# Last round of the projection stage: sharing the bf16 splitting between GpSimd and VectorE, and an earlier store of the values

A Trainium2 kernel in raw Bass, reviewed for correctness before it was run.

## The reference

~~~python
import numpy as np
import jax
import jax.numpy as jnp
def _softmax(x, axis=-1):
    return jax.nn.softmax(x, axis=axis)
def _gelu(x):
    return jax.nn.gelu(x, approximate=True)
def _silu(x):
    return jax.nn.silu(x)
def _sigmoid(x):
    return jax.nn.sigmoid(x)
def _layernorm(x, axis=-1, eps=1e-05):
    m = jnp.mean(x, axis=axis, keepdims=True)
    v = jnp.var(x, axis=axis, keepdims=True)
    return (x - m) / jnp.sqrt(v + eps)
def _scatter_add(tgt, idx, src, axis=0):
    return tgt.at[idx].add(src)
def _segment_sum(src, seg, n):
    return jax.ops.segment_sum(src, seg, n)
kernel_name = 'mk_macaron_d1_jaxref_r4_429858'
def setup_inputs(seed: int=0):
    np.random.seed(seed)
    _w = jnp.asarray
    def _L0_attn_setup():
        import jax, jax.numpy as jnp
        import numpy as np
        def _sin_rpe(Lq, d_model, dtype):
            inv_freq = 1.0 / 10000.0 ** (jnp.arange(0, d_model, 2, dtype=jnp.float32) / d_model)
            pos = jnp.arange(-(Lq - 1), Lq, dtype=jnp.float32)
            ang = pos[:, None] * inv_freq[None, :]
            emb = jnp.zeros((2 * Lq - 1, d_model), dtype=jnp.float32)
            emb = emb.at[:, 0::2].set(jnp.sin(ang)).at[:, 1::2].set(jnp.cos(ang))
            return emb.astype(dtype)
        def _rel_shift(x):
            B, H, Lq, Lr = x.shape
            xp = jnp.concatenate([jnp.zeros((B, H, Lq, 1), x.dtype), x], axis=-1)
            xp = xp.reshape(B, H, Lr + 1, Lq)
            return xp[:, :, 1:].reshape(B, H, Lq, Lr)[..., Lr - Lq:]
        key = jax.random.key(seed)
        ks = jax.random.split(key, 7)
        B, Lq, D, H = (1, 512, 256, 16)
        d_head = D // H
        s = 0.02
        return {'w': jax.random.normal(ks[0], (B, Lq, D), jnp.float32), 'Wq': jax.random.normal(ks[1], (D, D), jnp.float32) * s, 'Wk': jax.random.normal(ks[2], (D, D), jnp.float32) * s, 'Wv': jax.random.normal(ks[3], (D, D), jnp.float32) * s, 'Wr': jax.random.normal(ks[4], (D, D), jnp.float32) * s, 'u_bias': jax.random.normal(ks[5], (H, d_head), jnp.float32) * 0.02, 'v_bias': jax.random.normal(ks[6], (H, d_head), jnp.float32) * 0.02}
    _L0_attn_in = _L0_attn_setup()
    def _L0_ffn_setup():
        import jax, jax.numpy as jnp
        import numpy as np
        TOP_K = 2
        key = jax.random.key(seed)
        k1, k2, k3, k4 = jax.random.split(key, 4)
        B_, S, D = (4, 2048, 256)
        E, R = (8, 16)
        x = jax.random.normal(k1, (B_, S, D), dtype=jnp.float32)
        Wg = jax.random.normal(k2, (D, E), dtype=jnp.float32) * 0.02
        A = jax.random.normal(k3, (E, D, R), dtype=jnp.float32) * 0.02
        Bm = jax.random.normal(k4, (E, R, D), dtype=jnp.float32) * 0.02
        return {'x': x, 'Wg': Wg, 'A': A, 'B': Bm}
    _L0_ffn_in = _L0_ffn_setup()
    _d = {'L0_attn_w': _L0_attn_in['w'], 'L0_attn_Wq': _L0_attn_in['Wq'], 'L0_attn_Wk': _L0_attn_in['Wk'], 'L0_attn_Wv': _L0_attn_in['Wv'], 'L0_attn_Wr': _L0_attn_in['Wr'], 'L0_attn_u_bias': _L0_attn_in['u_bias'], 'L0_attn_v_bias': _L0_attn_in['v_bias'], 'L0_ffn_Wg': _L0_ffn_in['Wg'], 'L0_ffn_A': _L0_ffn_in['A'], 'L0_ffn_B': _L0_ffn_in['B']}
    _x0 = _d['L0_attn_w']
    _d['L0_attn_w'] = jax.random.normal(jax.random.fold_in(jax.random.key(seed), 1), (2, 2048, 256), dtype=_x0.dtype)
    del _x0
    return _d
def reference(L0_attn_w, L0_attn_Wq, L0_attn_Wk, L0_attn_Wv, L0_attn_Wr, L0_attn_u_bias, L0_attn_v_bias, L0_ffn_Wg, L0_ffn_A, L0_ffn_B):
    def _L0_attn_ref(w, Wq, Wk, Wv, Wr, u_bias, v_bias):
        import jax, jax.numpy as jnp
        import numpy as np
        def _sin_rpe(Lq, d_model, dtype):
            inv_freq = 1.0 / 10000.0 ** (jnp.arange(0, d_model, 2, dtype=jnp.float32) / d_model)
            pos = jnp.arange(-(Lq - 1), Lq, dtype=jnp.float32)
            ang = pos[:, None] * inv_freq[None, :]
            emb = jnp.zeros((2 * Lq - 1, d_model), dtype=jnp.float32)
            emb = emb.at[:, 0::2].set(jnp.sin(ang)).at[:, 1::2].set(jnp.cos(ang))
            return emb.astype(dtype)
        def _rel_shift(x):
            B, H, Lq, Lr = x.shape
            xp = jnp.concatenate([jnp.zeros((B, H, Lq, 1), x.dtype), x], axis=-1)
            xp = xp.reshape(B, H, Lr + 1, Lq)
            return xp[:, :, 1:].reshape(B, H, Lq, Lr)[..., Lr - Lq:]
        B, Lq, D = w.shape
        H, d_head = u_bias.shape
        scale = 1.0 / np.sqrt(d_head).astype(np.float32)
        r = _sin_rpe(Lq, D, w.dtype)
        q = (w @ Wq.T).reshape(B, Lq, H, d_head).transpose(0, 2, 1, 3)
        k = (w @ Wk.T).reshape(B, Lq, H, d_head).transpose(0, 2, 1, 3)
        v = (w @ Wv.T).reshape(B, Lq, H, d_head).transpose(0, 2, 1, 3)
        rp = (r @ Wr.T).reshape(2 * Lq - 1, H, d_head).transpose(1, 0, 2)
        AC = jnp.einsum('bhid,bhjd->bhij', q + u_bias[None, :, None, :], k)
        BD = jnp.einsum('bhid,hjd->bhij', q + v_bias[None, :, None, :], rp)
        BD = _rel_shift(BD)
        attn = jax.nn.softmax((AC + BD) * scale, axis=-1)
        out = jnp.einsum('bhij,bhjd->bhid', attn, v)
        return out.transpose(0, 2, 1, 3).reshape(B, Lq, D)
    def _L0_ffn_ref(x, Wg, A, B):
        import jax, jax.numpy as jnp
        import numpy as np
        TOP_K = 2
        D = x.shape[-1]
        E = Wg.shape[-1]
        xs = x.reshape(-1, D)
        gate_logits = xs @ Wg
        topw, sel = jax.lax.top_k(gate_logits, TOP_K)
        topw = jax.nn.softmax(topw.astype(jnp.float32), axis=-1).astype(x.dtype)
        cw = jnp.sum(jax.nn.one_hot(sel, E, dtype=x.dtype) * topw[..., None], axis=1)
        h = jnp.einsum('td,edr->ter', xs, A)
        hw = h * cw[..., None]
        out = jnp.einsum('ter,erd->td', hw, B)
        return out.reshape(x.shape)
    x = L0_attn_w
    x = x + 0.5 * _L0_ffn_ref(_layernorm(x, axis=-1), L0_ffn_Wg, L0_ffn_A, L0_ffn_B)
    x = x + _L0_attn_ref(_layernorm(x, axis=-1), L0_attn_Wq, L0_attn_Wk, L0_attn_Wv, L0_attn_Wr, L0_attn_u_bias, L0_attn_v_bias)
    x = x + 0.5 * _L0_ffn_ref(_layernorm(x, axis=-1), L0_ffn_Wg, L0_ffn_A, L0_ffn_B)
    return x
_drawn_inputs = setup_inputs
def setup_inputs(seed=0):
    import zlib
    import numpy as np
    out = dict(_drawn_inputs(seed))
    spreads = {}
    factors = {'L0_attn_Wq': 8.0,
     'L0_attn_Wk': 8.0,
     'L0_attn_Wv': 7.583,
     'L0_attn_Wr': 8.0,
     'L0_attn_u_bias': 8.0,
     'L0_attn_v_bias': 8.0,
     'L0_ffn_Wg': 3.617,
     'L0_ffn_A': 3.114,
     'L0_ffn_B': 3.123}
    for name, (base, spread) in spreads.items():
        noise = np.random.default_rng([zlib.crc32(name.encode()), seed]).standard_normal(out[name].shape)
        drawn = base * np.exp(spread * noise) if base else spread * noise
        out[name] = jnp.asarray(drawn.astype(out[name].dtype))
    for name, factor in factors.items():
        out[name] = (out[name] * factor).astype(out[name].dtype)
    return out
~~~

## The kernel before

This version passed the check below.

Parts that the change does not touch are left out, as marked.

~~~python
from contextlib import ExitStack
import concourse.bass as bass
from concourse import mybir
ALU = mybir.AluOpType
ACT = mybir.ActivationFunctionType
AX = mybir.AxisListType
F32 = mybir.dt.float32
BF16 = mybir.dt.bfloat16
U32 = mybir.dt.uint32
P = 128
Q_PARTS = (0, 0, 0, 1, 1, 2)
EPS = 1e-5
def build_program(nc, x, wq_t, wk_t, wv_t, wr_t, u_bias, bias_blocks, w_in, w_out, pos_t, ident, fold, iota, out):
    NB, L, D = x.shape
    E = iota.shape[2]
    ER = w_out.shape[0]
    R = ER // E
    H, DH = 16, D // 16
    KT = D // P
    NI = L // P
    NPOS = 2 * L
    WIN = L + P
    TG = 4
    GT = TG * P
    GB = L // GT
    NG = NB * GB
    HEADS = NB * H
    STACK = len(Q_PARTS) * DH
    VW = DH + 1
    SCALE = float(DH) ** -0.5
    NEG = -3.0e38
    BANK = 512
    assert (P, D, DH, KT, ER) == (128, 256, 16, 2, 128)
    ctx = ExitStack()
    with ctx:
        def sb(name, shape, dt=F32):
            return ctx.enter_context(nc.sbuf_tensor(name, shape, dt))
        def sem(name):
            return ctx.enter_context(nc.semaphore(name))
        def banks(c, tag):
            return [c.enter_context(nc.psum_tensor(f"bank{i}_{tag}", [P, BANK], F32)) for i in range(8)]
        qu_parts = nc.dram_tensor("qu_parts", (3, HEADS * DH, L), BF16, kind="Internal").ap()
        k_parts = nc.dram_tensor("k_parts", (3, HEADS * DH, L), BF16, kind="Internal").ap()
        pos_parts = nc.dram_tensor("pos_parts", (3, H * DH, NPOS), BF16, kind="Internal").ap()
        pos_bias_parts = nc.dram_tensor("pos_bias_parts", (3, H, NPOS), BF16, kind="Internal").ap()
        v_heads = nc.dram_tensor("v_heads", (HEADS, P, NI * VW), F32, kind="Internal").ap()
        x_one = nc.dram_tensor("x_one", (NB, L, D), F32, kind="Internal").ap()
        attended = nc.dram_tensor("attended", (HEADS, P, NI * DH), F32, kind="Internal").ap()
# ... lines 49 to 56 left out
        NORM_STEPS = 2 * TG + 1
        FFN_STEPS = NORM_STEPS + 3 * TG + 7
        LANES = 2
        NPAIR = GB // LANES
# ... lines 61 to 65 left out
        def ffn_buffers(c, banks_of_lane, tag):
            def s(name, shape, dt=F32):
                return c.enter_context(nc.sbuf_tensor(f"{name}_{tag}", shape, dt))
# ... lines 69 to 77 left out
        def ffn_sems(tag):
            names = ("var", "rooted", "normed", "norm_tp", "norm_t", "hidden", "diff", "exp", "gated", "gated_tp", "gated_t",
                     "ffn", "chain", "y")
            return {n: sem(f"{n}_{tag}") for n in names}
        def wait_apart(eng, semaphore, count):
            eng.wait_ge(semaphore, count)
            eng.nop(nofuse=True)
        def layer_norm(dve, B, S, base, no, tile, normed):
            chain = S["chain"]
# ... lines 87 to 99 left out
            for t in range(TG):
                dve.tensor_scalar(by_head(B["norm"][:, t, :]), tile(t), B["mean_var"][:, t, 0:1],
                                  B["rstd"][:, t:t + 1], ALU.subtract, ALU.mult).then_inc(normed, 1)
        def pairs(one_bank, width):
            return one_bank[:, 0:2 * width].rearrange("p (t c) -> p t c", t=2)
# ... lines 105 to 107 left out
        def ffn_dve(dve, B, S, g, base, no, tile, y_tile, y_free=None):
# ... lines 109 to 122 left out
            dve.wait_ge(chain, n + TG)
            dve.tensor_tensor(B["diff"][:, :], B["top"][:, :, 1], B["top"][:, :, 0], ALU.subtract)\
               .then_inc(S["diff"], 1)
            for t in range(TG):
# ... lines 127 to 208 left out
        FT, RING = 4, 6
        GQ = FT * P
        QW = GQ + 16
        RUNS = ((0, 3), (3, 2), (5, 1))
        NLOAD = 16 * len(RUNS)
        def first_of_head(name, shape, dt=BF16):
            return ctx.enter_context(nc.sbuf_tensor(name, shape, dt))
        q = [first_of_head(f"q{i}", [STACK + 3, QW]) for i in range(RING)]
        vs = [first_of_head("vs0", [P, NI, VW], F32)]
        ks = [first_of_head("ks0", [STACK, L])]
        pos = [first_of_head("pos0", [STACK + 3, NPOS])]
# ... lines 220 to 224 left out
        def load_same(sp, dst, src, row, lo, n, loaded):
            for first, count in RUNS:
                part = Q_PARTS[first]
                sp.dma_start(dst[first * DH:(first + count) * DH, 0:n],
                             src[part:part + 1, bass.ds(row, DH), lo:lo + n].rearrange("s r n -> r s n")
                             .to_broadcast([DH, count, n]))\
                    .then_inc(loaded, 16)
# ... lines 232 to 238 left out
        def load_values(sp, dst, head, loaded):
            sp.dma_start(dst[:, :, :].rearrange("p t w -> p (t w)"),
                         v_heads[bass.ds(head, 1), :, :].rearrange("o p n -> p (o n)")).then_inc(loaded, 16)
        with ExitStack() as c1:
            def s1(name, shape, dt=F32):
                return c1.enter_context(nc.sbuf_tensor(name, shape, dt))
# ... lines 245 to 248 left out
            QB = 32
            blocks_sb = s1("blocks_sb", [P, 2, KT, QB])
            pos_sb = s1("pos_sb", [P, 2, KT, BANK])
            NPJ = 2 * KT
            NSPLIT = 2 * KT
            NPC = NPOS // BANK
            PER_BANK = P // QB
            ROUNDS = NG // LANES
            bank = banks(c1, "one")
            LB, LS = [], []
            for lane in range(LANES):
                tag = f"one{lane}"
                second = dict(norm=s1(f"normed2_{lane}", [P, TG, D]), norm_t=s1(f"normed2_t{lane}", [P, KT, GT]),
                              stats=s1(f"stats2_{lane}", [P, TG, 6]), mean_var=s1(f"mean_var2_{lane}", [P, TG, 2]),
                              rstd=s1(f"rstd2_{lane}", [P, TG]), var=s1(f"var2_{lane}", [P, TG]),
                              root=s1(f"root2_{lane}", [P, TG]), bank=bank[4 + 2 * lane:6 + 2 * lane])
                LB.append(dict(ffn_buffers(c1, two_banks(bank, lane), tag), second=second,
                               x_one=[s1(f"x_one_sb{lane}_{u}", [P, TG, D]) for u in range(2)],
                               v=s1(f"v_sb{lane}", [P, H, TG, VW]), proj=s1(f"proj{lane}", [P, NPJ, BANK]),
                               part=s1(f"part{lane}", [P, NSPLIT, 3, BANK], BF16),
                               rest=s1(f"rest{lane}", [P, NSPLIT, BANK])))
                names = ("normed2", "norm2_tp", "norm2_t", "projected", "proj_out", "v_projected", "v_out",
                         "part1", "rest1", "part2", "part3", "v_padded", "v_stored", "x_one_stored")
                LS.append(dict(ffn_sems(tag), **{n: sem(f"{n}_{lane}") for n in names},
                               second={n: sem(f"{n}2_{lane}") for n in ("chain", "var", "rooted")},
                               stored=[sem(f"stored{i}_{lane}") for i in range(NSPLIT)]))
            x_loaded = [sem(f"x_loaded{b}") for b in range(NB)]
            pos_loaded = [sem(f"pos_loaded{i}") for i in range(2)]
            blocks_ready, biased = sem("blocks_ready"), sem("biased")
            block = c1.enter_context(nc.Block())
            assert LANES == KT
            def chunks_in(slot):
                return len(range(slot, NPC, NSPLIT)) + (PER_BANK if slot == NPC % NSPLIT else 0)
            SPLIT_AT = 6
            SPLITS = list(range(SPLIT_AT, SPLIT_AT + NSPLIT))
            SLOTS = 18
            POS_SLOTS = (0, 0, 0, 0, 4, 8, 11, 14, 17)
            def pos_bank(m):
                return bank[4 + m]
            def bias_bank(lane):
                return bank[6 + lane]
            def by_round(first, first_slots, second, second_slots, positions):
                for i in range(ROUNDS + 1):
                    both = [(second_slots, second(lane, i - 1)) for lane in range(LANES)] if i else []
                    if i < ROUNDS:
                        both += [(first_slots, first(lane, i)) for lane in range(LANES)]
                    for slot in range(SLOTS):
                        if i == 0:
                            for c, at in enumerate(POS_SLOTS):
                                if at == slot:
                                    positions(c)
                        for slots, lane in both:
                            if slot in slots:
                                next(lane, "ended")
            def batch_and_group(lane, i):
                return i // NPAIR, i % NPAIR * LANES + lane
            @block.sync
            def _(sp):
                def load_pos(c):
                    sp.dma_start(pos_sb[:, c % 2],
                                 pos_t[:, c * BANK:(c + 1) * BANK].rearrange("(k p) n -> p k n", p=P))\
                        .then_inc(pos_loaded[c % 2], 16)
                def store_pos(c):
                    for m, (B, S) in enumerate(zip(LB, LS)):
                        sp.wait_ge(S["part3"], c + 1)
                        sp.dma_start(pos_parts[:, m * P:(m + 1) * P, c * BANK:(c + 1) * BANK].rearrange("s r n -> r s n"),
                                     B["part"][:, c % NSPLIT]).then_inc(S["stored"][c % NSPLIT], 16)
                def store_pos_bias():
                    for lane, (B, S) in enumerate(zip(LB, LS)):
                        sp.wait_ge(S["part3"], NPC + 1)
                        for i in range(PER_BANK):
                            first = (lane * PER_BANK + i) * BANK
                            sp.dma_start(pos_bias_parts[:, :, first:first + BANK].rearrange("s h n -> h s n"),
                                         B["part"][i * QB:i * QB + H, NPC % NSPLIT])\
                                .then_inc(S["stored"][NPC % NSPLIT], 16)
                sp.dma_start(wr_sb[:, :, :], wr_t.rearrange("(k p) n -> p k n", p=P)).then_inc(w_loaded, 16)
                load_pos(0)
                load_pos(1)
                for dst, src in ((w_in_sb, w_in), (wq_sb, wq_t), (wk_sb, wk_t), (wv_sb, wv_t)):
                    sp.dma_start(dst[:, :, :], src.rearrange("(k p) n -> p k n", p=P)).then_inc(w_loaded, 16)
                for dst, src in ((w_out_sb, w_out), (ident_sb, ident), (fold_sb, fold), (iota_sb, iota)):
                    sp.dma_start(dst.ap(), src).then_inc(w_loaded, 16)
                sp.dma_start(blocks_sb[:, :, :, :], bias_blocks.rearrange("p (i k h) -> p i k h", i=2, k=KT))\
                    .then_inc(w_loaded, 16)
                with nc.allow_non_contiguous_dma(reason="256 biases"):
                    sp.dma_start(bias_sb[:, :], u_bias.rearrange("(k p) -> p k", p=P)).then_inc(w_loaded, 16)
                def load_x(b):
                    sp.dma_start(x_all[:, b * NI:(b + 1) * NI, :], x[b].rearrange("(n p) d -> p n d", p=P))\
                      .then_inc(x_loaded[b], 16)
                for S in LS:
                    for s in S["stored"] + [S["v_stored"], S["x_one_stored"]]:
                        sp.sem_inc(s, 16)
                def positions(c):
                    if 1 < c < NPC:
                        for S in LS:
                            sp.wait_ge(S["projected"], c - 1)
                        load_pos(c)
                    if c < NB:
                        load_x(c)
                    if c:
                        store_pos(c - 1)
                    if c == NPC:
                        store_pos_bias()
                def first(lane, i):
                    B, S = LB[lane], LS[lane]
                    b, q = batch_and_group(lane, i)
                    sp.wait_ge(S["y"], (i + 1) * TG)
                    sp.dma_start(token_tiles(x_one)[:, (b * GB + q) * TG:(b * GB + q + 1) * TG, :],
                                 B["x_one"][i % 2][:, :, :]).then_inc(S["x_one_stored"], 16)
                    yield
                def second(lane, i):
                    B, S = LB[lane], LS[lane]
                    b, q = batch_and_group(lane, i)
                    if lane == 0 and i == ROUNDS - 1:
                        load_first_head()
                    for j in range(NSPLIT):
                        sp.wait_ge(S["part3"], i * NSPLIT + (NPC + 1 + j + 1))
                        dst = (qu_parts, k_parts)[j // KT]
                        row = b * (H * DH) + (j % KT) * P
                        sp.dma_start(dst[:, row:row + P, q * GT:(q + 1) * GT].rearrange("s r n -> r s n"), B["part"][:, j])\
                          .then_inc(S["stored"][j], 16)
                        yield
                    sp.wait_ge(S["v_out"], (i + 1) * TG)
                    sp.dma_start(v_heads[b * H:(b + 1) * H, :, q * (TG * VW):(q + 1) * (TG * VW)]
                                 .rearrange("h p n -> p h n"),
                                 B["v"][:, :, :, :].rearrange("p h t w -> p h (t w)")).then_inc(S["v_stored"], 16)
                def load_first_head():
                    for S in LS:
                        for j in range(NSPLIT):
                            sp.wait_ge(S["stored"][j], 16 * (1 + ROUNDS // NB + chunks_in(j)))
                        sp.wait_ge(S["v_stored"], 16 * (1 + ROUNDS // NB))
                    sp.wait_ge(q_padded, 2 * RING)
                    load_apart(sp, pos[0], pos_parts, 0, NPOS, head_pos_loaded[0], RUNS)
                    load_head_bias(sp, pos[0], 0, head_pos_loaded[0])
                    load_same(sp, q[0], qu_parts, 0, 0, QW, q_loaded[0])
                    load_apart(sp, ks[0], k_parts, 0, L, ks_loaded[0], RUNS)
                    for j in range(1, FT):
                        load_same(sp, q[j], qu_parts, 0, j * GQ, GQ if j == FT - 1 else QW, q_loaded[j])
                    load_values(sp, vs[0], 0, vs_loaded[0])
                by_round(first, [SLOTS - 1], second, SPLITS + [SPLIT_AT + NSPLIT], positions)
                for S in LS:
                    for j in range(NSPLIT):
                        sp.wait_ge(S["stored"][j], 16 * (1 + ROUNDS + chunks_in(j)))
                    sp.wait_ge(S["v_stored"], 16 * (1 + ROUNDS))
                    sp.wait_ge(S["x_one_stored"], 16 * (1 + ROUNDS))
            @block.tensor
            def _(pe):
                def project_bias(c):
                    lane, i = c // PER_BANK, c % PER_BANK
                    for m, (B, S) in enumerate(zip(LB, LS)):
                        pe.wait_ge(S["proj_out"], c + 1)
                        last = pe.matmul(bias_bank(lane)[i * QB:(i + 1) * QB, :], lhsT=blocks_sb[:, 1, m, :],
                                         rhs=B["proj"][:, c % NPJ, :], start=(m == 0), stop=(m == KT - 1))
# ... lines 402 to 404 left out
                def positions(c):
                    if c == NPC:
                        project_bias(c - 1)
                        return
# ... lines 409 to 418 left out
                def first(lane, i):
                    B, S = LB[lane], LS[lane]
# ... lines 421 to 423 left out
                def second(lane, i):
                    B, S = LB[lane]["second"], LS[lane]
                    pe.wait_ge(S["normed2"], (i + 1) * TG)
                    if i:
                        pe.wait_ge(S["v_out"], i * TG)
                    else:
                        for other in LS:
                            pe.wait_ge(other["proj_out"], NPC)
                            pe.wait_ge(other["rest1"], NPC + 1)
                    transpose_normed(pe, B, S["norm2_tp"])
                    yield
                    pe.wait_ge(S["norm2_t"], (i + 1) * KT)
                    for j in range(NPJ):
                        w_sb, m = (wq_sb, wk_sb)[j // KT], j % KT
                        if j >= 2:
                            pe.wait_ge(S["proj_out"], i * NPJ + (NPC + j - 1))
                        for kt in range(KT):
                            last = pe.matmul(B["bank"][j % 2][:, :], lhsT=w_sb[:, kt, m * P:(m + 1) * P],
# ... lines 442 to 446 left out
                    for h in range(2):
                        pe.wait_ge(S["proj_out"], i * NPJ + (NPC + 2 + h + 1))
                        for t in (2 * h, 2 * h + 1):
                            for kt in range(KT):
# ... lines 451 to 456 left out
            def _(act):
# ... lines 458 to 460 left out
                def positions(c):
                    for m, (B, S) in enumerate(zip(LB, LS)):
                        if c < NPC:
                            act.wait_ge(S["projected"], c + 1)
                            if c >= NPJ:
                                act.wait_ge(S["rest1"], c - NPJ + 1)
                                act.wait_ge(biased, c - NPJ + 1)
                            act.copy(B["proj"][:, c % NPJ, :], pos_bank(m)[:, :]).then_inc(S["proj_out"], 1)
                            act.wait_ge(S["proj_out"], c + 1)
                            whole = B["proj"][:, c % NPJ, :]
                        else:
                            act.wait_ge(biased, (m + 1) * PER_BANK)
                            whole = bias_bank(m)[:, :]
                        act.wait_ge(S["stored"][c % NSPLIT], 16 * (c // NSPLIT + 1))
                        act.activation(B["part"][:, c % NSPLIT, 0, :], whole, ACT.Identity,
                                       scale=-1.0, bias=0.0).then_inc(S["part1"], 1)
                def first(lane, i):
                    yield from ffn_act(act, LB[lane], LS[lane], i, i + 1)
                def second(lane, i):
                    B, S = LB[lane], LS[lane]
# ... lines 481 to 487 left out
                    def project_out(j):
                        act.wait_ge(S["projected"], i * NPJ + (NPC + j + 1))
                        act.copy(B["proj"][:, j, :], two["bank"][j % 2][:, :]).then_inc(S["proj_out"], 1)
                    def part_1(j):
                        act.wait_ge(S["proj_out"], i * NPJ + (NPC + j + 1))
                        act.wait_ge(S["stored"][j], 16 * (i + 1 + chunks_in(j)))
                        act.activation(B["part"][:, j, 0, :], B["proj"][:, j, :], ACT.Identity,
                                       scale=1.0 if j < KT else -1.0, bias=bias_sb[:, j:j + 1] if j < KT else 0.0)\
                            .then_inc(S["part1"], 1)
                    act.wait_ge(S["rest1"], i * NSPLIT + NPC + 1)
                    if i == 0:
                        act.wait_ge(biased, NPC)
                    project_out(0)
                    project_out(1)
# ... lines 502 to 512 left out
                    for t in range(TG):
                        act.wait_ge(S["v_projected"], 2 * i + (t // 2 + 1))
                        if t == 0:
                            act.wait_ge(S["v_stored"], 16 * (i + 1))
                        act.copy(B["v"][:, :, t, 0:DH], by_head(pairs(two["bank"][t // 2], D)[:, t % 2, :]))\
                           .then_inc(S["v_out"], 1)
                by_round(first, [1, 4, 8, 15], second, [1, 4, 5] + SPLITS + [SPLIT_AT + NSPLIT], positions)
            @block.vector
            def _(dve):
                def rest_1(B, S, number, slot, p, by, op):
                    dve.wait_ge(S["part1"], number + 1)
                    whole = B["proj"][:, p, :] if p is not None else bias_bank(LS.index(S))[:, :]
                    dve.scalar_tensor_tensor(B["rest"][:, slot, :], whole, by, B["part"][:, slot, 0, :],
                                             op, ALU.subtract).then_inc(S["rest1"], 1)
                for i in range(RING):
                    dve.memset(q[i][0:STACK, GQ:QW], 0.0).then_inc(q_padded, 1)
                    dve.memset(q[i][STACK:STACK + 3, :], 1.0).then_inc(q_padded, 1)
                dve.wait_ge(w_loaded, 16 * 11)
                dve.tensor_tensor(blocks_sb[:, 1, :, :], blocks_sb[:, 1, :, :], blocks_sb[:, 0, :, :], ALU.subtract)\
                   .then_inc(blocks_ready, 1)
                def positions(c):
                    for B, S in zip(LB, LS):
                        if c >= NSPLIT:
                            dve.wait_ge(S["part3"], c - NSPLIT + 1)
                        rest_1(B, S, c, c % NSPLIT, c % NPJ if c < NPC else None, -1.0, ALU.mult)
                def first(lane, i):
                    B, S = LB[lane], LS[lane]
                    b, q = batch_and_group(lane, i)
                    dve.wait_ge(x_loaded[b], 16)
                    yield from ffn_dve(dve, B, S, i, i * FFN_STEPS, i + 1,
                                       lambda t: by_head(x_all[:, b * NI + q * TG + t, :]),
                                       lambda t: by_head(B["x_one"][i % 2][:, t, :]), S["x_one_stored"])
                def second(lane, i):
                    B, S = LB[lane], LS[lane]
                    wait_apart(dve, S["y"], (i + 1) * TG)
                    yield from layer_norm(dve, B["second"], S["second"], i * NORM_STEPS, i + 1,
                                          lambda t: by_head(B["x_one"][i % 2][:, t, :]), S["normed2"])
                    yield
                    for j in range(NSPLIT):
                        dve.wait_ge(S["part3"], i * NSPLIT + (NPC + 1 + j - (NSPLIT - 1)) if i else NPC + 1)
                        rest_1(B, S, i * NSPLIT + (NPC + 1 + j), j, j,
                               bias_sb[:, j:j + 1] if j < KT else -1.0, ALU.add if j < KT else ALU.mult)
                        yield
                by_round(first, list(range(4)) + list(range(5, 15)) + [SLOTS - 1], second, list(range(4)) + SPLITS,
                         positions)
            @block.gpsimd
            def _(pool):
                for B, S in zip(LB, LS):
                    pool.memset(B["v"][:, :, :, DH:VW], 1.0).then_inc(S["v_padded"], 1)
                def parts_2_and_3(B, S, number, slot):
                    wait_apart(pool, S["rest1"], number + 1)
                    pool.tensor_copy(B["part"][:, slot, 1, :], B["rest"][:, slot, :]).then_inc(S["part2"], 1)
                    pool.wait_ge(S["part2"], number + 1)
                    pool.tensor_tensor(B["part"][:, slot, 2, :], B["rest"][:, slot, :], B["part"][:, slot, 1, :],
                                       ALU.subtract).then_inc(S["part3"], 1)
                for c in range(NPC + 1):
                    for B, S in zip(LB, LS):
                        parts_2_and_3(B, S, c, c % NSPLIT)
                for i in range(ROUNDS):
                    for j in range(NSPLIT):
                        for B, S in zip(LB, LS):
                            parts_2_and_3(B, S, i * NSPLIT + (NPC + 1 + j), j)
        QUAD, SRC = 32, 2
        MWIN = L + QUAD
        to_move = sb("to_move", [P, SRC * FT, MWIN])
        to_move_runs = to_move[:, :, :].rearrange("p t w -> p (t w)")
        x_again = to_move_runs[:, 0:NB * NI * D].rearrange("p (n d) -> p n d", d=D)
        attended_sb = to_move_runs[:, NB * NI * D:2 * NB * NI * D].rearrange("p (h t d) -> p h t d", h=HEADS, t=NI)
        x_again_loaded = [sem(f"x_one_loaded{b}") for b in range(NB)]
        assert 2 * NB * NI * D <= SRC * FT * MWIN and HEADS * NI * DH == NB * NI * D
        with ExitStack() as c2:
            def s2(name, shape, dt=F32):
                return c2.enter_context(nc.sbuf_tensor(name, shape, dt))
            def ps2(name, width):
                return c2.enter_context(nc.psum_tensor(name, [P, width], F32))
            CLUSTER = 4
            MOVE_ORDER = [CLUSTER * c + i for i in range(CLUSTER) for c in range(QUAD // CLUSTER)]
            DST, HALVES = 3, 2
            NK, NH = L // BANK, 2
            HALF = L // NH
            TILES, GROUPS = HEADS * NI, HEADS * NI // FT
            ITEMS = FT * NK + 1
            NT = 12 * NI
            FIRST, STEPS = 4, 2
            PAIR = NB * NI
            POS_AHEAD, AC_AHEAD = 11, 2
            PSL = 4
            assert FIRST + STEPS * NT < TILES - 3 * NI // 2 and NT % (FT * DST) == 0 and NT % (FT * RING) == 0 and NT % (2 * PAIR) == 0
            low = s2("low", [P, 16, NH])
            score = s2("score", [P, DST * FT, MWIN])
            ks.append(s2("ks1", [STACK, L], BF16))
            pos.append(s2("pos1", [STACK + 3, NPOS], BF16))
            vs.append(s2("vs1", [P, NI, VW]))
            prob_t = s2("prob_t", [P, PSL, BANK])
            acc_sb = s2("acc_sb", [P, FT * P])
            rden = s2("rden", [P, FT])
            head_out = s2("head_out", [P, 2, NI, DH])
            POS = [ps2(f"pos_bank{i}", BANK) for i in range(3)]
            AC = ps2("ac_bank", HALF)
            PT = [ps2(f"pt_bank{i}", BANK) for i in range(2)]
            ACC = ps2("acc_bank", FT * P)
# ... lines 614 to 622 left out
            block = c2.enter_context(nc.Block())
            def tile_steps(eng, body, past):
                for k in range(FIRST):
                    body(0, k)
                with eng.Fori(0, STEPS) as step:
                    for k in range(FIRST, FIRST + NT):
                        body(step, k)
# ... lines 630 to 643 left out
            def use_of_two(step, n, per_step):
                return step * (per_step // 2) + n // 2
            def wait_copied(eng, step, k, c):
                done, names = (copied_act, BY_ACT) if (k % FT, c) in BY_ACT else (copied, BY_DVE)
                eng.wait_ge(done, group(step, k // FT) * len(names) + (names.index((k % FT, c)) + 1))
            def use_of_dst(step, j):
                return step * (NT // FT // DST) + j // DST
            def slot(k):
                return k % (DST * FT)
            MADE_AT = (range(0), range(0, 6), range(6, 12), range(12, ITEMS))
            FOLD_AT = MADE_AT[0].stop
            ACT_COPIES = ((1, 3), (), (3,), (3,))
            COPIES = [(k, c) for k in range(FT) for c in range(NK)]
            BY_ACT = [(k, c) for k, c in COPIES if c in ACT_COPIES[k]]
            BY_DVE = [(k, c) for k, c in COPIES if c not in ACT_COPIES[k]]
# ... lines 659 to 662 left out
            def made_at(k, h):
                items = MADE_AT[k % FT]
                middle = (items.start + items.stop) // 2
                return range(items.start, middle) if h == 0 else range(middle, items.stop)
            RUN = FT * MWIN - QUAD
            score_runs = score[:, :, :].rearrange("p t w -> p (t w)")
            @block.gpsimd
            def _(pool):
                def move(step, j):
                    wait_apart(pool, pos_out, group(step, j) * ITEMS + ITEMS)
                    if there(step, FT * (j - DST)):
                        wait_apart(pool, turned, tile(step, FT * (j - DST + 1)) * NK)
                    src, dst = j % SRC * FT, j % DST * FT
                    first = src * MWIN + QUAD - 1
                    for s in MOVE_ORDER:
                        pool.dma_start(score_runs[s::QUAD, dst * MWIN:dst * MWIN + RUN],
                                       to_move_runs[s::QUAD, first - s:first - s + RUN]).then_inc(moved[j % DST], 16)
                for j in range(DST):
                    move(0, j)
                with pool.Fori(0, STEPS) as step:
                    for j in range(DST, DST + NT // FT):
                        move(step, j)
# ... lines 685 to 687 left out
            def _(sp):
                def head(step, h):
                    return h % NB * H + step * (NT // PAIR) + h // NB
                def load_q(step, j):
                    load_same(sp, q[j % RING], qu_parts, head(step, j // FT) * DH, j % FT * GQ,
                              GQ if j % FT == FT - 1 else QW, q_loaded[j % RING])
                def load_ks(step, h, runs):
                    load_apart(sp, ks[h % 2], k_parts, head(step, h) * DH, L, ks_loaded[h % 2], runs)
# ... lines 696 to 704 left out
                POS_RUN_AT = (4, 7, 10)
                KS_FIRST, KS_RUN_AT, VS_AT = 13, (0, 2, 5), 9
# ... lines 707 to 710 left out
                def body(step, k):
                    if isinstance(step, int) and tile(step, k) == TILES - 4:
                        load_stage_two()
                    j = k // FT + RING - 1
                    if k % FT == 1 and group_there(step, j):
                        if k >= FT:
                            contents_made(step, k - 2)
                        load_q(step, j)
                    pair = k // PAIR + 1
                    if k % PAIR in POS_RUN_AT and there(step, pair * PAIR):
                        if k % PAIR == POS_RUN_AT[0]:
                            positions_made(step, k + POS_AHEAD)
# ... lines 723 to 726 left out
                    h = (k + NI - KS_FIRST) // NI + 1
                    if at in KS_RUN_AT and h > 1 and head_there(step, h):
                        if at == 0:
                            contents_made(step, k + AC_AHEAD)
                        load_ks(step, h, [RUNS[KS_RUN_AT.index(at)]])
                    h = k // NI + 1
                    if k % NI == VS_AT and head_there(step, h):
                        wait_apart(sp, weighed, tile(step, k) * NK)
                        load_vs(step, h)
                    h = (k - 3) // NI - 1
                    if k % NI == 3 and head_there(step, h):
                        wait_apart(sp, fin_used, group(step, (h + 1) * FT))
                        store(step, h)
# ... lines 740 to 759 left out
            def _(pe):
# ... lines 761 to 773 left out
                def positions(step, j, m):
                    number = group(step, j) * ITEMS + m
                    k, c = j * FT + m // NK, m % NK
                    if m == 0:
                        pe.wait_ge(q_loaded[j % RING], use_of_q(step, j) * NLOAD + NLOAD)
                    if m == 0 and k % PAIR == 0:
                        pe.wait_ge(pos_loaded[k // PAIR % 2], use_of_two(step, k // PAIR, NT // PAIR) * (NLOAD + 16) + (NLOAD + 16))
                    if m == FOLD_AT + 2:
# ... lines 782 to 784 left out
                    elif m == FOLD_AT or m == FOLD_AT + 1:
                        if j or not isinstance(step, int):
                            pe.wait_ge(pos_out, number - 1)
                    elif j or m > 2 or not isinstance(step, int):
                        pe.wait_ge(pos_out, number - 2)
                    if m < ITEMS - 1:
                        last = quads(ring(m), 0, step, k, c * BANK, BANK)
                    else:
                        for f in range(FT):
                            last = quads(ring(m), f * QUAD, step, j * FT + f, L, QUAD)
                    last.then_inc(pos_full, 1)
                def fold(step, k):
                    j = fold_no(k)
                    pe.wait_ge(acc_out, group(step, j) + 1)
                    if there(step, k + 1 + POS_AHEAD):
                        pe.wait_ge(pos_out, group(step, (k + 1 + POS_AHEAD) // FT) * ITEMS + (FOLD_AT - 2))
                    else:
                        pe.wait_ge(pos_out, GROUPS * ITEMS)
                        pe.wait_ge(fin_used, group(step, j))
                    for f in range(FT):
                        last = pe.matmul(POS[FOLD_AT % 3][:, f * VW:(f + 1) * VW],
                                         lhsT=acc_sb[:, f * P:(f + 1) * P], rhs=fold_sb[:, 0:VW], start=True, stop=True)
                    last.then_inc(fin_full, 1)
# ... lines 808 to 923 left out
            def _(dve):
                def add(step, k, h):
# ... lines 926 to 931 left out
                    dve.tensor_tensor_reduce(cols, AC[:, :], cols, SCALE,
                                             low[:, slot(k), h - 1:h] if h else -NEG, ALU.add, ALU.min,
                                             low[:, slot(k), h:h + 1]).then_inc(added, 1)
                def copy(step, k, c):
                    dve.wait_ge(turned, tile(step, k) * NK + (c + 1))
# ... lines 937 to 967 left out
        with ExitStack() as c3:
            def s3(name, shape):
                return c3.enter_context(nc.sbuf_tensor(name, shape, F32))
            LANES2 = GB
            bank = banks(c3, "two")
            LB = [dict(ffn_buffers(c3, two_banks(bank, lane), f"two{lane}"), y=s3(f"y_sb{lane}", [P, TG, D]))
                  for lane in range(LANES2)]
            GROUPS_DONE = NB * NPAIR
            LS = [dict(LS[lane] if lane < LANES else ffn_sems(f"two{lane}"), y_stored=sem(f"y_stored{lane}"),
# ... lines 977 to 984 left out
            LN_STEPS, FFN_TO_GATED = 5, 10
# ... lines 986 to 1032 left out
            def _(dve):
                def group(lane, b):
                    B, S = LB2[b][lane], LS2[b][lane]
# ... lines 1036 to 1073 left out
def kernel(**inputs):
# ... lines 1075 to 1082 left out
    fold = np.tile(np.eye(32, dtype=np.float32), (4, 1))
# ... lines 1084 to 1095 left out
    args = {n: nc.dram_tensor(n, a.shape, mybir.dt.from_np(a.dtype), kind="ExternalInput").ap()
            for n, a in arrays.items()}
    out = nc.dram_tensor("out", x.shape, F32, kind="ExternalOutput").ap()
# ... lines 1099 to 1102 left out
~~~

## The change

In the last round of the first stage no feed-forward work is left, so VectorE has spare time while GpSimd must split the projections of both lanes. The change makes `parts_2_and_3` take an engine and has VectorE split lane 1's four projections itself in that round, while GpSimd keeps lane 0. It also issues the last round's value store before the key stores, so that the store overlaps the remaining splits. All earlier rounds keep their order.

~~~diff
--- before.py
+++ after.py
@@ -301,8 +301,14 @@
                             if slot in slots:
                                 next(lane, "ended")
             def batch_and_group(lane, i):
                 return i // NPAIR, i % NPAIR * LANES + lane
+            def parts_2_and_3(eng, B, S, number, slot):
+                wait_apart(eng, S["rest1"], number + 1)
+                eng.tensor_copy(B["part"][:, slot, 1, :], B["rest"][:, slot, :]).then_inc(S["part2"], 1)
+                eng.wait_ge(S["part2"], number + 1)
+                eng.tensor_tensor(B["part"][:, slot, 2, :], B["rest"][:, slot, :], B["part"][:, slot, 1, :],
+                                  ALU.subtract).then_inc(S["part3"], 1)
             @block.sync
             def _(sp):
                 def load_pos(c):
                     sp.dma_start(pos_sb[:, c % 2],
@@ -348,8 +354,13 @@
                     if c:
                         store_pos(c - 1)
                     if c == NPC:
                         store_pos_bias()
+                def store_values(B, S, i, b, q):
+                    sp.wait_ge(S["v_out"], (i + 1) * TG)
+                    sp.dma_start(v_heads[b * H:(b + 1) * H, :, q * (TG * VW):(q + 1) * (TG * VW)]
+                                 .rearrange("h p n -> p h n"),
+                                 B["v"][:, :, :, :].rearrange("p h t w -> p h (t w)")).then_inc(S["v_stored"], 16)
                 def first(lane, i):
                     B, S = LB[lane], LS[lane]
                     b, q = batch_and_group(lane, i)
                     sp.wait_ge(S["y"], (i + 1) * TG)
@@ -361,18 +372,18 @@
                     b, q = batch_and_group(lane, i)
                     if lane == 0 and i == ROUNDS - 1:
                         load_first_head()
                     for j in range(NSPLIT):
+                        if j == KT and i == ROUNDS - 1:
+                            store_values(B, S, i, b, q)
                         sp.wait_ge(S["part3"], i * NSPLIT + (NPC + 1 + j + 1))
                         dst = (qu_parts, k_parts)[j // KT]
                         row = b * (H * DH) + (j % KT) * P
                         sp.dma_start(dst[:, row:row + P, q * GT:(q + 1) * GT].rearrange("s r n -> r s n"), B["part"][:, j])\
                           .then_inc(S["stored"][j], 16)
                         yield
-                    sp.wait_ge(S["v_out"], (i + 1) * TG)
-                    sp.dma_start(v_heads[b * H:(b + 1) * H, :, q * (TG * VW):(q + 1) * (TG * VW)]
-                                 .rearrange("h p n -> p h n"),
-                                 B["v"][:, :, :, :].rearrange("p h t w -> p h (t w)")).then_inc(S["v_stored"], 16)
+                    if i < ROUNDS - 1:
+                        store_values(B, S, i, b, q)
                 def load_first_head():
                     for S in LS:
                         for j in range(NSPLIT):
                             sp.wait_ge(S["stored"][j], 16 * (1 + ROUNDS // NB + chunks_in(j)))
@@ -551,28 +562,24 @@
                     for j in range(NSPLIT):
                         dve.wait_ge(S["part3"], i * NSPLIT + (NPC + 1 + j - (NSPLIT - 1)) if i else NPC + 1)
                         rest_1(B, S, i * NSPLIT + (NPC + 1 + j), j, j,
                                bias_sb[:, j:j + 1] if j < KT else -1.0, ALU.add if j < KT else ALU.mult)
+                        if lane == LANES - 1 and i == ROUNDS - 1:
+                            parts_2_and_3(dve, B, S, i * NSPLIT + (NPC + 1 + j), j)
                         yield
                 by_round(first, list(range(4)) + list(range(5, 15)) + [SLOTS - 1], second, list(range(4)) + SPLITS,
                          positions)
             @block.gpsimd
             def _(pool):
                 for B, S in zip(LB, LS):
                     pool.memset(B["v"][:, :, :, DH:VW], 1.0).then_inc(S["v_padded"], 1)
-                def parts_2_and_3(B, S, number, slot):
-                    wait_apart(pool, S["rest1"], number + 1)
-                    pool.tensor_copy(B["part"][:, slot, 1, :], B["rest"][:, slot, :]).then_inc(S["part2"], 1)
-                    pool.wait_ge(S["part2"], number + 1)
-                    pool.tensor_tensor(B["part"][:, slot, 2, :], B["rest"][:, slot, :], B["part"][:, slot, 1, :],
-                                       ALU.subtract).then_inc(S["part3"], 1)
                 for c in range(NPC + 1):
                     for B, S in zip(LB, LS):
-                        parts_2_and_3(B, S, c, c % NSPLIT)
+                        parts_2_and_3(pool, B, S, c, c % NSPLIT)
                 for i in range(ROUNDS):
                     for j in range(NSPLIT):
-                        for B, S in zip(LB, LS):
-                            parts_2_and_3(B, S, i * NSPLIT + (NPC + 1 + j), j)
+                        for B, S in zip(LB, LS[:-1] if i == ROUNDS - 1 else LS):
+                            parts_2_and_3(pool, B, S, i * NSPLIT + (NPC + 1 + j), j)
         QUAD, SRC = 32, 2
         MWIN = L + QUAD
         to_move = sb("to_move", [P, SRC * FT, MWIN])
         to_move_runs = to_move[:, :, :].rearrange("p t w -> p (t w)")
~~~

## The check

The check is the build for the chip, then a run in the instruction-level simulator with its race detector on. The run must end, and the outputs must be finite and agree with the reference within bounds. The ways it can end:

A. it passes
B. a data race: two accesses to the same memory (SBUF, PSUM or DRAM) that nothing orders, a PSUM bank conflict among them
C. a semaphore race: a wait that different increments can meet, or an increment or clear that is not ordered with a wait and can change what the wait sees
D. deadlock or hang: instructions wait on each other for ever, whether the build finds the cycle, the simulator stops, or the run times out
E. NaN or inf turns up in an output or on the way
F. wrong values: finite, but they differ from the reference by more than the check allows
G. a read of memory that was never written or still holds another tile's data, or an access out of bounds
H. the build refuses the kernel: no space, an operand or instruction that the hardware rules do not allow, or a check of the builder such as low-precision accumulation
I. the chip stops the program with an error

## The review, before the run

Sizes: L=2048, NB=2, GB=4, NG=8, LANES=2, ROUNDS=4, NPC=8, NSPLIT=4. Per lane, chunks 0..8 are positions and bias. Round i has chunks 9+4i..12+4i, so round 2 is 17..20 and round 3 is 21..24.

**Increment totals on lane 1.** GpSimd now makes 9+12=21 increments each of `part2` and `part3`, and VectorE makes the last four of each. The total is still 25, so every wait is eventually met. `LS[:-1]` and `lane == LANES - 1` select complementary lanes.

**Order between the two incrementing engines (least trusted).** Before, one in-order engine made every increment of `part2` and `part3`, so a count named a chunk. Now VectorE's chunk 21 needs an order after GpSimd's chunk 20.
- The VectorE wait before `rest_1` at i=3, j=0 is `part3 >= 12+9+0-3 = 18`. That covers chunks 0..17 only.
- `rest_1` then waits for `part1 >= 22`. ACT's `part_1(0)` waits for `stored[0]`, the round 2 store of slot 0, which is chunk 17 again.
- `wait_apart(eng, S["rest1"], number + 1)` waits on VectorE's own increment.
- The round 3 layer norm waits on `y`, which does not pass through GpSimd. ACT's `v_stored` wait comes after its `part_1` calls.

In the shown code, nothing puts GpSimd's chunks 18, 19 and 20 before VectorE's `tensor_copy(...).then_inc(S["part2"], 1)` for chunk 21. With `part2` at 18, that increment makes it 19. GpSimd's wait `part2 >= 19` for chunk 18 could then pass without its own copy having completed, and its subtract would read `part[:, 1, 1, :]` too early.

**`part3` has the same weakness.** VectorE's wait for `part2 >= 22` needs all 21 GpSimd copies plus its own. It therefore does follow GpSimd's copy of chunk 20, but not the subtract of chunk 20.
- VectorE's first `part3` increment can stand in for GpSimd's 21st.
- SP's round 2, j=3 wait is `part3 >= 8+9+3+1 = 21`. It can be met by 20 from GpSimd and one from VectorE, and the store would then read an unfinished `part[:, 3]`.
- VectorE's own wait of 21 at j=3, which protects `rest[:, 3]`, can likewise be met by its own increments.

In real time GpSimd is probably long finished, because a feed-forward tail and a layer norm lie between the rounds. Values would then come out right, but a detector that asks which increments can meet a wait sees two unordered writers. The second stage keeps `copied_act` and `copied` separate per engine; this change does not.

**SP reorder.** The early `store_values` waits for `v_out >= 16` before the stores of j=2 and 3. ACT reaches its value copies after `part_1(0..3)`, which need only round 2 stores, and after `v_stored >= 64`, the seed plus rounds 0..2. No cycle. Each lane still stores its values once per round, so the final `16 * (1 + ROUNDS)` holds.

**`load_first_head`.** It waits for 48 on `v_stored`, covering batch 0. Round 2's value copy itself waits for 48, so a round 2 store cannot substitute. Safe.

**Reuse of `part[:, j]`.** VectorE's writes follow `part1`, which follows `stored[j]` of the previous round. Safe against SP's store of the slot.

**Deadlock on VectorE.** GpSimd's pending lane 1 chunks need only `rest1` increments already issued. Lane 0 stays wholly on GpSimd. No cycle.

**Operands and numerics.** The same fp32-to-bf16 copy and subtract run on VectorE. All operands are in SBUF over all 128 partitions, starting in one quadrant. Shapes and bounds are unchanged, and no PSUM access is added.

**Uninitialised reads.** `rest` and `part[..., 0, :]` are written before VectorE reads them. The ones column of `v` is untouched.

Chances: A 14%, B 8%, C 73%, D 2%, E 0.5%, F 1%, G 0.5%, H 0.5%, I 0.5%.

Forecast: C

## The result

The version failed with a semaphore race.

~~~text
SemaphoreRace: DVE (I-2223) increments semaphore 172:part2_1 from 21 to 22 and is not ordered after Pool (I-2452)'s wait for it >= 19, which can be met by Pool (I-2450) (incremented it to 19) and also by this update: on hardware the wait may pass after either.
~~~

## The repair

A later version passed the same check. Against the failing version:

~~~diff
--- before.py
+++ after.py
@@ -268,18 +268,19 @@
                                part=s1(f"part{lane}", [P, NSPLIT, 3, BANK], BF16),
                                rest=s1(f"rest{lane}", [P, NSPLIT, BANK])))
                 names = ("normed2", "norm2_tp", "norm2_t", "projected", "proj_out", "v_projected", "v_out",
                          "part1", "rest1", "part2", "part3", "v_padded", "v_stored", "x_one_stored")
                 LS.append(dict(ffn_sems(tag), **{n: sem(f"{n}_{lane}") for n in names},
                                second={n: sem(f"{n}2_{lane}") for n in ("chain", "var", "rooted")},
                                stored=[sem(f"stored{i}_{lane}") for i in range(NSPLIT)]))
             x_loaded = [sem(f"x_loaded{b}") for b in range(NB)]
             pos_loaded = [sem(f"pos_loaded{i}") for i in range(2)]
+            part2_last, part3_last = sem("part2_last"), sem("part3_last")
             blocks_ready, biased = sem("blocks_ready"), sem("biased")
             block = c1.enter_context(nc.Block())
             assert LANES == KT
             def chunks_in(slot):
                 return len(range(slot, NPC, NSPLIT)) + (PER_BANK if slot == NPC % NSPLIT else 0)
             SPLIT_AT = 6
             SPLITS = list(range(SPLIT_AT, SPLIT_AT + NSPLIT))
             SLOTS = 18
             POS_SLOTS = (0, 0, 0, 0, 4, 8, 11, 14, 17)
@@ -296,24 +297,18 @@
                         if i == 0:
                             for c, at in enumerate(POS_SLOTS):
                                 if at == slot:
                                     positions(c)
                         for slots, lane in both:
                             if slot in slots:
                                 next(lane, "ended")
             def batch_and_group(lane, i):
                 return i // NPAIR, i % NPAIR * LANES + lane
-            def parts_2_and_3(eng, B, S, number, slot):
-                wait_apart(eng, S["rest1"], number + 1)
-                eng.tensor_copy(B["part"][:, slot, 1, :], B["rest"][:, slot, :]).then_inc(S["part2"], 1)
-                eng.wait_ge(S["part2"], number + 1)
-                eng.tensor_tensor(B["part"][:, slot, 2, :], B["rest"][:, slot, :], B["part"][:, slot, 1, :],
-                                  ALU.subtract).then_inc(S["part3"], 1)
             @block.sync
             def _(sp):
                 def load_pos(c):
                     sp.dma_start(pos_sb[:, c % 2],
                                  pos_t[:, c * BANK:(c + 1) * BANK].rearrange("(k p) n -> p k n", p=P))\
                         .then_inc(pos_loaded[c % 2], 16)
                 def store_pos(c):
                     for m, (B, S) in enumerate(zip(LB, LS)):
                         sp.wait_ge(S["part3"], c + 1)
@@ -369,19 +364,22 @@
                     yield
                 def second(lane, i):
                     B, S = LB[lane], LS[lane]
                     b, q = batch_and_group(lane, i)
                     if lane == 0 and i == ROUNDS - 1:
                         load_first_head()
                     for j in range(NSPLIT):
                         if j == KT and i == ROUNDS - 1:
                             store_values(B, S, i, b, q)
-                        sp.wait_ge(S["part3"], i * NSPLIT + (NPC + 1 + j + 1))
+                        if lane == LANES - 1 and i == ROUNDS - 1:
+                            sp.wait_ge(part3_last, j + 1)
+                        else:
+                            sp.wait_ge(S["part3"], i * NSPLIT + (NPC + 1 + j + 1))
                         dst = (qu_parts, k_parts)[j // KT]
                         row = b * (H * DH) + (j % KT) * P
                         sp.dma_start(dst[:, row:row + P, q * GT:(q + 1) * GT].rearrange("s r n -> r s n"), B["part"][:, j])\
                           .then_inc(S["stored"][j], 16)
                         yield
                     if i < ROUNDS - 1:
                         store_values(B, S, i, b, q)
                 def load_first_head():
                     for S in LS:
@@ -558,33 +556,43 @@
                     wait_apart(dve, S["y"], (i + 1) * TG)
                     yield from layer_norm(dve, B["second"], S["second"], i * NORM_STEPS, i + 1,
                                           lambda t: by_head(B["x_one"][i % 2][:, t, :]), S["normed2"])
                     yield
                     for j in range(NSPLIT):
                         dve.wait_ge(S["part3"], i * NSPLIT + (NPC + 1 + j - (NSPLIT - 1)) if i else NPC + 1)
                         rest_1(B, S, i * NSPLIT + (NPC + 1 + j), j, j,
                                bias_sb[:, j:j + 1] if j < KT else -1.0, ALU.add if j < KT else ALU.mult)
                         if lane == LANES - 1 and i == ROUNDS - 1:
-                            parts_2_and_3(dve, B, S, i * NSPLIT + (NPC + 1 + j), j)
+                            dve.wait_ge(S["rest1"], i * NSPLIT + (NPC + 1 + j + 1))
+                            dve.tensor_copy(B["part"][:, j, 1, :], B["rest"][:, j, :]).then_inc(part2_last, 1)
+                            dve.wait_ge(part2_last, j + 1)
+                            dve.tensor_tensor(B["part"][:, j, 2, :], B["rest"][:, j, :], B["part"][:, j, 1, :],
+                                              ALU.subtract).then_inc(part3_last, 1)
                         yield
                 by_round(first, list(range(4)) + list(range(5, 15)) + [SLOTS - 1], second, list(range(4)) + SPLITS,
                          positions)
             @block.gpsimd
             def _(pool):
                 for B, S in zip(LB, LS):
                     pool.memset(B["v"][:, :, :, DH:VW], 1.0).then_inc(S["v_padded"], 1)
+                def parts_2_and_3(B, S, number, slot):
+                    wait_apart(pool, S["rest1"], number + 1)
+                    pool.tensor_copy(B["part"][:, slot, 1, :], B["rest"][:, slot, :]).then_inc(S["part2"], 1)
+                    pool.wait_ge(S["part2"], number + 1)
+                    pool.tensor_tensor(B["part"][:, slot, 2, :], B["rest"][:, slot, :], B["part"][:, slot, 1, :],
+                                       ALU.subtract).then_inc(S["part3"], 1)
                 for c in range(NPC + 1):
                     for B, S in zip(LB, LS):
-                        parts_2_and_3(pool, B, S, c, c % NSPLIT)
+                        parts_2_and_3(B, S, c, c % NSPLIT)
                 for i in range(ROUNDS):
                     for j in range(NSPLIT):
                         for B, S in zip(LB, LS[:-1] if i == ROUNDS - 1 else LS):
-                            parts_2_and_3(pool, B, S, i * NSPLIT + (NPC + 1 + j), j)
+                            parts_2_and_3(B, S, i * NSPLIT + (NPC + 1 + j), j)
         QUAD, SRC = 32, 2
         MWIN = L + QUAD
         to_move = sb("to_move", [P, SRC * FT, MWIN])
         to_move_runs = to_move[:, :, :].rearrange("p t w -> p (t w)")
         x_again = to_move_runs[:, 0:NB * NI * D].rearrange("p (n d) -> p n d", d=D)
         attended_sb = to_move_runs[:, NB * NI * D:2 * NB * NI * D].rearrange("p (h t d) -> p h t d", h=HEADS, t=NI)
         x_again_loaded = [sem(f"x_one_loaded{b}") for b in range(NB)]
         assert 2 * NB * NI * D <= SRC * FT * MWIN and HEADS * NI * DH == NB * NI * D
         with ExitStack() as c2:
~~~

## Which parts matter

Each of these was run through the same check:

- only the part of the repair at lines 277 to 277 (from `blocks_ready, biased = sem("blocks_ready"), sem("biased")`) of the failing version: failed with a semaphore race, as before
- the repair without its part at lines 305 to 310 (from `def parts_2_and_3(eng, B, S, number, slot):`) of the failing version: passed the check
- the repair without its part at lines 378 to 378 (from `sp.wait_ge(S["part3"], i * NSPLIT + (NPC + 1 + j + 1))`) of the failing version: deadlocked ("DeadlockException: Deadlock detected! / simulate(): machine quiescent with 5 timeline(s) still parked — deadlock: /   core 0 I-2495: parked on SemWait { wait: SyncWait { sync_type: semaphore, id: 97, ant_name: Some("barrier_Pool_Activation_PE_DVE_SP_release"), wait_mode: sem_ge_imm, wait_value: Some(1), wait_reg: None }, receive_overhead_ns: 4 }")

## Why

**The fault.** Lane 1's `part2` semaphore was raised by one engine in program order, and the change gave it a second. In the last round VectorE runs `parts_2_and_3(dve, B, S, i * NSPLIT + (NPC + 1 + j), j)` for `lane == LANES - 1`. GpSimd runs the same helper for the earlier chunks. Both do `.then_inc(S["part2"], 1)` and `.then_inc(S["part3"], 1)` on lane 1's semaphores. A count then names a chunk only if VectorE's first increment is ordered after all of GpSimd's work on lane 1, and no shown line does that.

**The arithmetic.** With NPC = 8 and NSPLIT = 4, chunk numbers are 9 + 4i + j.
- The wait for `>= 19` is `eng.wait_ge(S["part2"], number + 1)` with number 18, which is round 2, j = 1, on GpSimd.
- The increment from 21 to 22 is VectorE's copy for chunk 21, which is round 3, j = 0.
- Before that copy VectorE waits for `part3 >= 12 + 9 + 0 - 3 = 18`. This orders it after GpSimd's chunks 0 to 17 and no further.
- Another route, `part1`, goes through ACT's wait on `stored[0]`, the round 2 store of slot 0. That is chunk 17 again.

The first GpSimd wait left unordered is therefore the one for 19, as the tool says. In the simulated run GpSimd's copies for lane 1 had all finished, since the semaphore already stood at 21. The checker objects that VectorE's update could also have been the one to bring the count to 19.

**`part3`.** It has the same two writers. VectorE's wait for `part2 >= 22` puts it after GpSimd's copy of chunk 20, but not after the subtract. SP's round 2, j = 3 wait for 21 could be met by 20 increments from GpSimd and one from VectorE. The run stopped at `part2`, so this part follows from the code alone.

**What repairs it.** VectorE's splits now raise `part2_last` and `part3_last`, and wait on `part2_last`. SP's lane 1 wait in the last round becomes `sp.wait_ge(part3_last, j + 1)`. Each semaphore again has a single in-order incrementer, so this is a cure. In the last round VectorE's waits on lane 1's `part3` ask for 18 to 21, and GpSimd alone supplies 21.

**What the part runs decide.**
- Declaring the two semaphores alone failed as before.
- Without the SP line the kernel deadlocked. SP's first lane 1 store of the last round would wait for `part3 >= 22`. GpSimd's last lane 1 split before that raises it to 21, and VectorE no longer raises it at all. The excerpt prints only one of five parked timelines, at a barrier release, so SP's place is inferred from this count.
- Leaving the shared definition in place passed. In that run nothing calls it, because GpSimd's own `parts_2_and_3` shadows it and VectorE's copy is written out, so deleting it is unrelated to the fault.

The early `store_values` is untouched by the repair, so it is not a cause. VectorE's `rest1` wait also changed from `wait_apart` to a plain `wait_ge`. No run isolates that, and neither form orders VectorE behind GpSimd. Separating only `part2` was not run; by the count above, `part3` would still have two unordered writers.

## On a chip

The code allows harm: if GpSimd lagged, SP could store lane 1's `part[:, 3]` before GpSimd's last subtract on lane 1 had finished, giving wrong key parts. It would need GpSimd to fall behind by the feed-forward tail and layer norm that VectorE runs between the rounds. The simulated run shows GpSimd's copies for lane 1 already complete, and nothing shown says such a lag happens on a chip.

## The review in hindsight

The review forecast C and named the reported wait. The deciding step was to compute VectorE's guard, `part3 >= 12+9+0-3 = 18`, and to see that it covers chunks 0 to 17 only. It then closed the other routes (`part1` through `stored[0]`, `rest1`, `y`, `v_stored`) instead of assuming that one of them reached GpSimd's last chunks.

From that it wrote that "GpSimd's wait `part2 >= 19` for chunk 18 could then pass", which is the wait in the tool message. It also separated likely timing from proven order, which kept it from forecasting a pass on the ground that GpSimd "is probably long finished".

Its point that `copied_act` and `copied` are kept apart per engine in the second stage foreshadowed the repair. The deadlock and SP reorder checks held: the repair keeps the reorder and passes.

## What to carry to other kernels

When part of a loop's work moves to another engine, check every semaphore that work increments: a count no longer identifies an item once increments that are not ordered with each other can meet it in more than one way. Correct totals do not show this; compute the highest count the new engine has waited for before its first increment, directly or through other semaphores, and compare it with every wait on the old semaphore, whichever engine makes it. If there is a gap, one repair is to give the new engine its own semaphores and move each consumer's wait for the moved items with them, since leaving SP's wait on the old one here ended in deadlock.
